# A change to a kernel

A Trainium2 kernel in raw Bass. Each change is traced through the code before it is run; then its result is given, and at the end why.

## The inputs

From the reference program:

~~~python
kernel_name = 'mk_conv_preact_d1_conv_nchw256_r2_446599'
~~~

The reference program's inputs, by name, type and shape:

~~~text
x: float32 [8, 128, 32, 32]
L0_conv_wih_d: float32 [384, 128]
L0_conv_whh_d: float32 [384, 128]
L0_conv_cw_d: float32 [128, 128, 3]
L0_conv_cb_d: float32 [128]
L0_conv_wih_u: float32 [384, 128]
L0_conv_whh_u: float32 [384, 128]
L0_conv_cw_u: float32 [128, 128, 3]
L0_conv_cb_u: float32 [128]
L0_conv_wih_l: float32 [384, 128]
L0_conv_whh_l: float32 [384, 128]
L0_conv_cw_l: float32 [128, 128, 3]
L0_conv_cb_l: float32 [128]
L0_conv_wih_r: float32 [384, 128]
L0_conv_whh_r: float32 [384, 128]
L0_conv_cw_r: float32 [128, 128, 3]
L0_conv_cb_r: float32 [128]
L0_conv_w_comb: float32 [128, 512]
L0_conv_b_comb: float32 [128]
~~~

## The kernel

This version passes the check below.

~~~python
import concourse.bass as bass
import concourse.mybir as mybir
B, C, H, W = 8, 128, 32, 32
GROUPS = 32
GROUP_C = C // GROUPS
LINE = W
STEPS = H
COLS = B * LINE
PAD = LINE + 2
SPACE = H * W
DIRS = 3
GATES = 3
TAPS = 3
DIR_BLOCKS = 2 * GATES + TAPS
BLOCKS = DIRS + DIRS * DIR_BLOCKS
SETS = 2 * DIRS + 1
EPS = 1e-5
ACT_SCALE = 512.0
W_TOP = 2.0 ** 14
LEAST_SUM = 2.0 ** -100
HI, LO = 0, 1
COMB = DIRS
OUT_COLS = 512
STAT_ROWS = OUT_COLS // W
STATS_B = SPACE // OUT_COLS
CHUNK_ROWS = OUT_COLS // (B * W)
CHUNKS = H // CHUNK_ROWS
STORE_CHUNKS = 2
CONV_BANK = (0, 1, 1)
STORE_ROWS = STORE_CHUNKS * CHUNK_ROWS
RING = 6
COMB_SET = SETS - 1
ACT_IMAGES = (1, 4)
STRIP_COLS = 8
FRAME, STRIP, SECOND, CORE = range(4)
SET_GROUPS = ((0, 4), (4, SETS))
UNROLLED = 15
FRONT_WARM, CHAIN_WARM, TURN_WARM, LAST_WARM = 12, 4, 2, 7
class Cells:
    def __init__(self, rows, cols):
        self.rows, self.cols = slice(*rows), slice(*cols)
    def meets(self, rows, cols):
        return (self.rows.start < rows.stop and rows.start < self.rows.stop
                and self.cols.start < cols.stop and cols.start < self.cols.stop)
def ring_pieces(i):
    lo, end, width = 2 * i, H - 2 * i, W - 2 * i
    columns = [Cells((lo, end), (col, col + 1)) for col in (width - 1, width - 2)]
    rows = [Cells((row, row + 1), (0, width - 2)) for row in (lo, end - 1, lo + 1, end - 2)]
    return columns + rows
RINGS = H // 4
FIRST_ROWS = [Cells((row, row + 1), (0, W)) for row in (0, H - 1, 1, H - 2)]
FIRST_COLS = [Cells((2, H - 2), (col, col + 1)) for col in (W - 1, W - 2)]
SECOND_RING = ring_pieces(1)
AHEAD_PIECES = FIRST_ROWS + FIRST_COLS + SECOND_RING[0:3]
def pieces_of_blocks():
    found = {(1, 1): SECOND_RING[3:4], (1, 2): SECOND_RING[4:5], (2, 0): SECOND_RING[5:6]}
    for i in range(2, RINGS):
        for n, cells in enumerate(ring_pieces(i)):
            found.setdefault(divmod(2 * DIRS * i - 5 + n, DIRS), []).append(cells)
    return found
SPLIT_IN_BLOCK = pieces_of_blocks()
PIECES = AHEAD_PIECES + [cells for block in sorted(SPLIT_IN_BLOCK) for cells in SPLIT_IN_BLOCK[block]]
def pieces_until(rows, cols):
    return max(n + 1 for n, cells in enumerate(PIECES) if cells.meets(rows, cols))
POOL_UNITS = ("in 0", "rec 0", "conv 0", "in 1")
DVE_UNITS = ("conv 1", "rec 1", "in 2", "conv 2", "rec 2", "comb")
UNITS = POOL_UNITS + DVE_UNITS
COMB_BLOCK = UNROLLED - 1, 2
SECOND_ON_ACT = {(1, 2): (6,), (2, 0): (7,), (2, 1): (4,), (2, 2): (5,)}
SECOND_ON_DVE = {(1, 1): (0,), (1, 2): (1,), (2, 0): (2,), (2, 1): (3,)}
CORE_ON_ACT = {(3,0): (0,), (3,1): (1,), (3,2):(2,), (4,0): (3,), (4,1):(4,), (4,2):(5,), (5,1):(6,), (5,2):(7,)}
CORE_ON_DVE = {}
def images_of(table):
    return tuple(b for block in sorted(table) for b in table[block])
NORMED_ON_DVE = ((0, 1, 2, 3, 4), (0, 1, 2, 3, 4, 5), images_of(SECOND_ON_DVE), images_of(CORE_ON_DVE))
NORMED_ON_ACT = ((5, 6, 7), (6, 7), images_of(SECOND_ON_ACT), images_of(CORE_ON_ACT))
def part_of(cells):
    if cells.rows.stop <= 4 or cells.rows.start >= H - 4:
        return FRAME
    if cells.cols.start >= W - STRIP_COLS:
        return STRIP
    return SECOND if cells.rows.stop <= 8 or cells.rows.start >= H - 8 else CORE
def normed_until(part, tables):
    return sum(len(table) for table in tables[0:part + 1])
def build(nc, x_d, w_d, bias_d, out_d):
    from contextlib import ExitStack
    f32, f16, i32 = mybir.dt.float32, mybir.dt.float16, mybir.dt.int32
    ALU, ACT = mybir.AluOpType, mybir.ActivationFunctionType
    with ExitStack() as ctx:
        def sb(name, shape, dt):
            return ctx.enter_context(nc.sbuf_tensor(name, shape, dt))
        def sem(name):
            return ctx.enter_context(nc.semaphore(name))
        def per_dir(name):
            return [sem(f"{name}_{k}") for k in range(DIRS)]
        ctx_store = sb("ctx_store", [C, DIRS, STEPS, 2, PAD, B], f16)
        x_rows = sb("x_rows", [C, 2, H, W, B], f16)
        x32 = sb("x32", [C, B, H, W], f32)
        w_parts = sb("w_parts", [C, 2, BLOCKS, C], f16)
        rz = [sb(f"rz_{k}", [C, 2, COLS], f32) for k in range(DIRS)]
        npre = [sb(f"npre_{k}", [C, COLS], f32) for k in range(DIRS)]
        nval = [sb(f"nval_{k}", [C, COLS], f32) for k in range(DIRS)]
        hval = [sb(f"hval_{k}", [C, COLS], f32) for k in range(DIRS)]
        context = [sb(f"context_{k}", [C, PAD, B], f32) for k in range(DIRS)]
        h_parts = [sb(f"h_parts_{k}", [C, 2, COLS], f16) for k in range(DIRS)]
        biases = sb("biases", [C, DIRS + 1], f32)
        abs_sum = sb("abs_sum", [C, SETS], f32)
        pow2 = sb("pow2", [C, SETS], f32)
        w_scale = sb("w_scale", [C, SETS], f32)
        descale = sb("descale", [C, SETS], f32)
        first_sigmoid = sb("first_sigmoid", [C, 1], f32)
        group_avg = sb("group_avg", [C, C], f32)
        unit_diag = sb("unit_diag", [C, C], f32)
        ones = sb("ones", [SETS, C], f32)
        peak = [sb(f"peak_{n}", [SETS, 1], f32) for n in range(2)]
        peak_diag = [sb(f"peak_diag_{n}", [SETS, SETS], f32) for n in range(2)]
        image_sum = sb("image_sum", [C, len(ACT_IMAGES)], f32)
        minus_mean = sb("minus_mean", [C, len(ACT_IMAGES)], f32)
        square_sum = sb("square_sum", [C, len(ACT_IMAGES)], f32)
        stats = sb("stats", [C, B, STATS_B, 6], f32)
        meanvar = sb("meanvar", [C, B, 2], f32)
        gmean = sb("gmean", [C, B], f32)
        dev = sb("dev", [C, B], f32)
        gvar = sb("gvar", [C, B], f32)
        minus_half = sb("minus_half", [C, B], f32)
        x_scale = sb("x_scale", [C, B], f32)
        x_shift = sb("x_shift", [C, B], f32)
        stored = ctx_store[:].rearrange("p k t a l b -> p (k t a l b)")
        half = STEPS // 2 * 2 * PAD * B
        x_norm = stored[:, half:half + 2 * B * SPACE].bitcast(f32) \
            .rearrange("p (e h w o) -> p e h w o", e=B // 2, h=H, o=2)
        w32 = stored[:, 4 * half:4 * half + 2 * BLOCKS * C].bitcast(f32).rearrange("p (n c) -> p n c", n=BLOCKS)
        w_scaled32 = stored[:, half // 2:half // 2 + 2 * len(POOL_UNITS) * GATES * C].bitcast(f32) \
            .rearrange("p (u c) -> p u c", u=len(POOL_UNITS))
        unused = x_rows[:].rearrange("p a h w b -> p a (h w b)")
        magnitudes = unused[:, LO, 0:2 * BLOCKS * C].bitcast(f32).rearrange("p (n c) -> p n c", n=BLOCKS)
        summed = unused[:, HI, :].bitcast(f32).rearrange("p (i h w) -> p i h w", i=2 * len(ACT_IMAGES), h=H)
        y_sb = x_rows[:].rearrange("p a h w b -> p (a h w b)").bitcast(f32) \
            .rearrange("p (n b s) -> p n b s", n=CHUNKS // STORE_CHUNKS, b=B)
        def bank(name):
            return ctx.enter_context(nc.psum_tensor(name, [C, 512], f32))
        rz_bank = [bank(f"rz_bank_{k}") for k in range(DIRS)]
        n_bank = [bank(f"n_bank_{k}") for k in range(DIRS)]
        conv_bank = [bank(f"conv_bank_{i}") for i in range(2)]
        y_bank = [rz_bank[0], n_bank[0], rz_bank[1], n_bank[1], conv_bank[0], conv_bank[1]]
        peak_bank = [conv_bank[0], n_bank[2]]
        avg_bank, var_bank = conv_bank[1], rz_bank[0]
        w_loaded = [sem(f"w_loaded_{k}") for k in range(DIRS + 1)]
        bias_loaded = sem("bias_loaded")
        x_loaded = [sem(f"x_loaded_{b}") for b in range(B)]
        pool_built = sem("pool_built")
        sides_zero = sem("sides_zero")
        stats_done = sem("stats_done")
        aggr_done = sem("aggr_done")
        act_stats = sem("act_stats")
        act_moments = sem("act_moments")
        mean_avg = sem("mean_avg")
        dve_chain = sem("dve_chain")
        top_done = sem("top_done")
        inverse_done = sem("inverse_done")
        descale_done = sem("descale_done")
        spread_done = sem("spread_done")
        var_avg = sem("var_avg")
        var_eps = sem("var_eps")
        pow_done = sem("pow_done")
        x_factor = sem("x_factor")
        x_normed = sem("x_normed")
        x_normed_act = sem("x_normed_act")
        x_hi_done = sem("x_hi_done")
        x_lo_done = sem("x_lo_done")
        x_col_done = sem("x_col_done")
        sum_done = sem("sum_done")
        sums_turned = sem("sums_turned")
        peak_done = sem("peak_done")
        peak_spread = sem("peak_spread")
        scale_done = sem("scale_done")
        w_hi_done = sem("w_hi_done")
        w_scaled = sem("w_scaled")
        w_lo_pool = sem("w_lo_pool")
        w_lo_done = sem("w_lo_done")
        rz_ready = per_dir("rz_ready")
        n_ready = per_dir("n_ready")
        conv_ready = per_dir("conv_ready")
        sig_done = per_dir("sig_done")
        rh_done = per_dir("rh_done")
        npre_done = per_dir("npre_done")
        n_done = per_dir("n_done")
        zn_done = per_dir("zn_done")
        ctx_done = per_dir("ctx_done")
        ctx_hi_done = per_dir("ctx_hi_done")
        ctx_lo_done = per_dir("ctx_lo_done")
        h_done = per_dir("h_done")
        h_hi_done = per_dir("h_hi_done")
        h_lo_done = per_dir("h_lo_done")
        y_ready = sem("y_ready")
        x_biased = sem("x_biased")
        y_summed = sem("y_summed")
        y_stored = sem("y_stored")
        def line(k, step):
            return step if k == 0 else step * -1 + (STEPS - 1)
        def lagged(t, j, lag):
            return (j - lag) % DIRS, t + (j - lag) // DIRS
        def exists(step, last=STEPS - 1):
            return not isinstance(step, int) or 0 <= step <= last
        def is_first(step):
            return isinstance(step, int) and step == 0
        def blocks(eng, block, start):
            for t in range(1, UNROLLED):
                for j in range(DIRS):
                    if (t, j) >= start:
                        block(t, j)
            with eng.Fori(UNROLLED, STEPS - 1) as t:
                for j in range(DIRS):
                    block(t, j)
            for t in (STEPS - 1, STEPS):
                for j in range(DIRS):
                    block(t, j)
        def ahead(eng, *operands):
            for x in operands:
                if isinstance(x, int):
                    continue
                if isinstance(x, bass.AP):
                    eng.lower_ap(x)
                else:
                    eng.compute_val(x)
        def context_lines(k, s, part):
            return ctx_store[:, k, line(k, s), part, :, :].rearrange("p l b -> p (l b)")
        def w_block(part, k, n):
            return w_parts[:, part, DIRS + k * DIR_BLOCKS + n, :]
        def gate_scale(k):
            return descale[:, 2 * k:2 * k + 1]
        def residual(c):
            return x32[:, :, c * CHUNK_ROWS:(c + 1) * CHUNK_ROWS, :].rearrange("p b h w -> p b (h w)")
        def conv_scale(k):
            return descale[:, 2 * k + 1:2 * k + 2]
        def edges(ap):
            return ap.rearrange("p (g r) w -> p g (r w)", r=4)[:, 0:H // 4:H // 4 - 1, :]
        def strip(ap):
            return ap[:, 4:H - 4, W - STRIP_COLS:W]
        def second(ap):
            return ap.rearrange("p (g r) w -> p g r w", r=4)[:, 1:H // 4 - 1:H // 4 - 3, :, 0:W - STRIP_COLS]
        def core(ap):
            return ap[:, 8:H - 8, 0:W - STRIP_COLS]
        def piece(ap, part, cells):
            if cells.rows.stop - cells.rows.start == 1:
                line_of = ap[:, part, cells.rows.start, cells.cols, :]
            else:
                line_of = ap[:, part, cells.rows, cells.cols.start, :]
            return line_of.rearrange("p l (e o) -> p e l o", o=2)
        def piece_in(ap, cells):
            if cells.rows.stop - cells.rows.start == 1:
                return ap[:, :, cells.rows.start, cells.cols, :]
            return ap[:, :, cells.rows, cells.cols.start, :]
        def unit_blocks(unit):
            kind, *k = UNITS[unit].split()
            if kind == "comb":
                return COMB_SET, 0, DIRS
            k = int(k[0])
            first = DIRS + k * DIR_BLOCKS + GATES * ("in", "rec", "conv").index(kind)
            return 2 * k + (kind == "conv"), first, first + GATES
        def merged(ap):
            return ap.rearrange("p n c -> p (n c)")
        block = ctx.enter_context(nc.Block())
        @block.sync
        def _(sp):
            def load_weights(k):
                lo, hi = (DIRS + k * DIR_BLOCKS, DIRS + (k + 1) * DIR_BLOCKS) if k != COMB else (0, DIRS)
                sp.dma_start(w32[:, lo:hi, :], w_d[:, lo * C:hi * C].rearrange("p (n c) -> p n c", c=C)) \
                    .then_inc(w_loaded[k], 16)
            load_weights(0)
            load_weights(1)
            for b in range(B):
                sp.dma_start(x32[:, b, :, :], x_d[b, :, :, :]).then_inc(x_loaded[b], 16)
            for k in (2, COMB):
                load_weights(k)
            sp.dma_start(biases[:], bias_d).then_inc(bias_loaded, 16)
            whole = CHUNKS // STORE_CHUNKS - 1
            for n in range(whole):
                sp.wait_ge(y_summed, STORE_CHUNKS * (n + 1))
                sp.dma_start(out_d[:, :, n * STORE_ROWS:(n + 1) * STORE_ROWS, :]
                             .rearrange("b c h w -> c b (h w)"), y_sb[:, n, :, :]) \
                    .then_inc(y_stored, 16)
            for part in range(STORE_CHUNKS):
                c = STORE_CHUNKS * whole + part
                sp.wait_ge(y_summed, c + 1 + (CHUNK_ROWS - 1 if c == CHUNKS - 1 else 0))
                sp.dma_start(out_d[:, :, c * CHUNK_ROWS:(c + 1) * CHUNK_ROWS, :].rearrange("b c h w -> c b (h w)"),
                             y_sb[:, whole, :, part * CHUNK_ROWS * W:(part + 1) * CHUNK_ROWS * W]) \
                    .then_inc(y_stored, 16)
            sp.wait_ge(y_stored, 16 * (whole + STORE_CHUNKS))
        @block.gpsimd
        def _(pool):
            nc.gpsimd.memset(minus_half[:], -0.5)
            nc.gpsimd.memset(group_avg[:], 1.0 / GROUP_C).then_inc(pool_built, 1)
            groups = group_avg[:].rearrange("p (g c) -> p g c", g=GROUPS)
            pool.wait_ge(pool_built, 1)
            nc.gpsimd.affine_select(out=groups, in_=groups, compare_op=ALU.is_ge, fill=0.0, base=0,
                                    pattern=[[-GROUP_C, GROUPS], [0, GROUP_C]],
                                    channel_multiplier=1).then_inc(pool_built, 1)
            pool.wait_ge(pool_built, 2)
            nc.gpsimd.affine_select(out=groups, in_=groups, compare_op=ALU.is_ge, fill=0.0,
                                    base=GROUP_C - 1, pattern=[[GROUP_C, GROUPS], [0, GROUP_C]],
                                    channel_multiplier=-1).then_inc(pool_built, 1)
            nc.gpsimd.memset(ones[:], 1.0)
            nc.gpsimd.memset(unit_diag[:], 1.0).then_inc(pool_built, 1)
            pool.wait_ge(pool_built, 4)
            nc.gpsimd.affine_select(out=unit_diag[:], in_=unit_diag[:], compare_op=ALU.is_ge, fill=0.0, base=0,
                                    pattern=[[-1, C]], channel_multiplier=1).then_inc(pool_built, 1)
            pool.wait_ge(pool_built, 5)
            nc.gpsimd.affine_select(out=unit_diag[:], in_=unit_diag[:], compare_op=ALU.is_ge, fill=0.0, base=0,
                                    pattern=[[1, C]], channel_multiplier=-1).then_inc(pool_built, 1)
            for k in range(DIRS):
                nc.gpsimd.memset(context[k][:, 0:PAD:PAD - 1, :], 0.0).then_inc(sides_zero, 1)
            pool.wait_ge(scale_done, 1)
            for unit in range(len(POOL_UNITS)):
                n, lo, hi = unit_blocks(unit)
                nc.gpsimd.tensor_tensor(out=w_scaled32[:, unit, :], in0=merged(w32[:, lo:hi, :]),
                                        in1=w_scale[:, n:n + 1].to_broadcast([C, GATES * C]), op=ALU.mult) \
                    .then_inc(w_scaled, 1)
                pool.wait_ge(w_scaled, unit + 1)
                pool.wait_ge(w_hi_done, unit + 1)
                nc.gpsimd.tensor_tensor(out=merged(w_parts[:, LO, lo:hi, :]), in0=w_scaled32[:, unit, :],
                                        in1=merged(w_parts[:, HI, lo:hi, :]), op=ALU.subtract) \
                    .then_inc(w_lo_pool, 1)
            pool.wait_ge(var_eps, 1)
            nc.gpsimd.tensor_tensor(out=x_scale[:], in0=gvar[:], in1=minus_half[:], op=ALU.pow) \
                .then_inc(pow_done, 1)
        @block.scalar
        def _(act):
            act.wait_ge(pool_built, 1)
            nc.scalar.activation(first_sigmoid[:], minus_half[:, 0:1], ACT.Sigmoid)
            moments = [0]
            def moment(instruction):
                moments[0] += 1
                instruction.then_inc(act_moments, 1)
                act.wait_ge(act_moments, moments[0])
            def magnitude_sums(k):
                act.wait_ge(w_loaded[k], 16)
                for n, lo, hi in WEIGHT_SETS[2 * k:2 * k + 2]:
                    nc.scalar.activation(magnitudes[:, lo:hi, :], w32[:, lo:hi, :], ACT.Abs,
                                         accum_out=abs_sum[:, n:n + 1]).then_inc(sum_done, 1)
            def image_moments(b):
                i = ACT_IMAGES.index(b)
                act.wait_ge(x_loaded[b], 16)
                moment(nc.scalar.activation(summed[:, 2 * i, :, :], x32[:, b, :, :], ACT.Identity,
                                            accum_out=image_sum[:, i:i + 1]))
                moment(nc.scalar.activation(minus_mean[:, i:i + 1], image_sum[:, i:i + 1], ACT.Copy,
                                            scale=-1.0 / SPACE))
                nc.scalar.activation(meanvar[:, b, 0:1], minus_mean[:, i:i + 1], ACT.Copy, scale=-1.0) \
                    .then_inc(act_stats, 1)
                moment(nc.scalar.activation(summed[:, 2 * i + 1, :, :], x32[:, b, :, :], ACT.Square,
                                            bias=minus_mean[:, i:i + 1], accum_out=square_sum[:, i:i + 1]))
                nc.scalar.activation(meanvar[:, b, 1:2], square_sum[:, i:i + 1], ACT.Copy, scale=1.0 / SPACE) \
                    .then_inc(act_stats, 1)
            def weights_hi(unit):
                n, lo, hi = unit_blocks(unit)
                act.wait_ge(scale_done, 1 if n < SET_GROUPS[0][1] else 2)
                nc.scalar.activation(w_parts[:, HI, lo:hi, :], w32[:, lo:hi, :], ACT.Copy,
                                     scale=w_scale[:, n:n + 1]).then_inc(w_hi_done, 1)
            def normalise(b, cells):
                act.wait_ge(x_factor, 1)
                nc.scalar.activation(cells(x_norm[:, b // 2, :, :, b % 2]), cells(x32[:, b, :, :]), ACT.Identity,
                                     bias=x_shift[:, b:b + 1], scale=x_scale[:, b:b + 1]) \
                    .then_inc(x_normed_act, 1)
            def x_hi(cells):
                act.wait_ge(x_normed, normed_until(part_of(cells), NORMED_ON_DVE))
                act.wait_ge(x_normed_act, normed_until(part_of(cells), NORMED_ON_ACT))
                nc.scalar.activation(piece(x_rows, HI, cells), piece_in(x_norm, cells), ACT.Copy) \
                    .then_inc(x_hi_done, 1)
            magnitude_sums(0)
            magnitude_sums(1)
            image_moments(ACT_IMAGES[0])
            for unit in range(2):
                weights_hi(unit)
            image_moments(ACT_IMAGES[1])
            for unit in range(2, UNITS.index("in 2")):
                weights_hi(unit)
            for k in (2, COMB):
                magnitude_sums(k)
            for b in NORMED_ON_ACT[FRAME]:
                normalise(b, edges)
            for cells in FIRST_ROWS:
                x_hi(cells)
            act.wait_ge(bias_loaded, 16)
            act.wait_ge(sides_zero, DIRS)
            def gates(k, s):
                act.wait_ge(rz_ready[k], s + 1)
                if is_first(s):
                    nc.scalar.activation(rz[k][:, 1, :], rz_bank[k][:, COLS:2 * COLS],
                                         ACT.Sigmoid, scale=gate_scale(k)).then_inc(sig_done[k], 1)
                else:
                    nc.scalar.activation(rz[k][:].rearrange("p g c -> p (g c)"), rz_bank[k][:],
                                         ACT.Sigmoid, scale=gate_scale(k)).then_inc(sig_done[k], 1)
            def new_value(k, s):
                if is_first(s):
                    act.wait_ge(n_ready[k], 1)
                    nc.scalar.activation(nval[k][:], n_bank[k][:, 0:COLS], ACT.Tanh,
                                         scale=gate_scale(k)).then_inc(n_done[k], 1)
                else:
                    act.wait_ge(npre_done[k], s)
                    nc.scalar.activation(nval[k][:], npre[k][:], ACT.Tanh).then_inc(n_done[k], 1)
            def hidden(k, s):
                act.wait_ge(conv_ready[k], s + 1)
                nc.scalar.activation(hval[k][:], conv_bank[CONV_BANK[k]][:, 0:COLS], ACT.Tanh,
                                     bias=biases[:, k:k + 1], scale=conv_scale(k)).then_inc(h_done[k], 1)
            def context_hi(k, s):
                act.wait_ge(ctx_done[k], s + 1)
                nc.scalar.activation(context_lines(k, s, HI), context[k][:].rearrange("p l b -> p (l b)"),
                                     ACT.Copy, scale=ACT_SCALE).then_inc(ctx_hi_done[k], 1)
            def hidden_hi(k, s):
                act.wait_ge(h_done[k], s + 1)
                nc.scalar.activation(h_parts[k][:, HI, :], hval[k][:], ACT.Copy, scale=ACT_SCALE) \
                    .then_inc(h_hi_done[k], 1)
            def steps(t, j):
                now, nxt, before = lagged(t, j, 0), lagged(t, j, -1), lagged(t, j, 1)
                if isinstance(t, int):
                    for cells in SPLIT_IN_BLOCK.get((t, j), ()):
                        x_hi(cells)
                    if (t, j) == COMB_BLOCK:
                        weights_hi(UNITS.index("comb"))
                if exists(now[1]):
                    ahead(act, now[1], now[1] + 1, line(*now) * (2 * B * PAD))
                    new_value(*now)
                if exists(before[1], STEPS - 2):
                    hidden(*before)
                if exists(nxt[1]):
                    gates(*nxt)
                if exists(now[1]):
                    context_hi(*now)
                if exists(before[1], STEPS - 2):
                    hidden_hi(*before)
                if isinstance(t, int):
                    for b in SECOND_ON_ACT.get((t, j), ()):
                        normalise(b, second)
                    for b in CORE_ON_ACT.get((t, j), ()):
                        normalise(b, core)
            def opening():
                gates(0, 0)
                new_value(0, 0)
                gates(1, 0)
                new_value(1, 0)
                weights_hi(UNITS.index("in 2"))
                normalise(6, strip)
                normalise(7, strip)
                hidden(0, 0)
                hidden_hi(0, 0)
                x_hi(FIRST_COLS[0])
                weights_hi(UNITS.index("conv 2"))
                hidden(1, 0)
                hidden_hi(1, 0)
                gates(0, 1)
                x_hi(FIRST_COLS[1])
                gates(2, 0)
                new_value(2, 0)
                weights_hi(UNITS.index("rec 2"))
                new_value(0, 1)
                context_hi(2, 0)
                gates(1, 1)
                x_hi(SECOND_RING[0])
                context_hi(0, 1)
                x_hi(SECOND_RING[1])
                hidden(2, 0)
                hidden_hi(2, 0)
                x_hi(SECOND_RING[2])
            opening()
            blocks(act, steps, (1, 1))
            for c in range(CHUNKS):
                nc.scalar.activation(residual(c), residual(c), ACT.Identity,
                                     bias=biases[:, DIRS:DIRS + 1]).then_inc(x_biased, 1)
        @block.vector
        def _(dve):
            chained = [0]
            def chain(instruction):
                chained[0] += 1
                instruction.then_inc(dve_chain, 1)
                dve.wait_ge(dve_chain, chained[0])
            counted = [0]
            def image_stats(b):
                dve.wait_ge(x_loaded[b], 16)
                for i in range(STATS_B):
                    rows = slice(i * STAT_ROWS, (i + 1) * STAT_ROWS)
                    nc.vector.bn_stats(out=stats[:, b, i, :],
                                       in_=x32[:, b, rows, :].rearrange("p h w -> p (h w)")) \
                        .then_inc(stats_done, 1)
                counted[0] += STATS_B
                dve.wait_ge(stats_done, counted[0])
                nc.vector.bn_aggr(out=meanvar[:, b, :], in_=stats[:, b, :, :].rearrange("p i s -> p (i s)")) \
                    .then_inc(aggr_done, 1)
            def spread():
                dve.wait_ge(mean_avg, 1)
                chain(nc.vector.tensor_tensor(out=dev[:], in0=meanvar[:, :, 0], in1=avg_bank[:, 0:B],
                                              op=ALU.subtract))
                chain(nc.vector.tensor_tensor(out=dev[:], in0=dev[:], in1=dev[:], op=ALU.mult))
                nc.vector.tensor_tensor(out=dev[:], in0=dev[:], in1=meanvar[:, :, 1],
                                        op=ALU.add).then_inc(spread_done, 1)
                nc.vector.tensor_copy(gmean[:], avg_bank[:, 0:B])
            def variance():
                dve.wait_ge(var_avg, 1)
                nc.vector.tensor_scalar(gvar[:], var_bank[:, 0:B], EPS, ACT_SCALE ** -2, ALU.add,
                                        ALU.mult).then_inc(var_eps, 1)
            def shift():
                dve.wait_ge(pow_done, 1)
                nc.vector.scalar_tensor_tensor(x_shift[:], gmean[:], -1.0, x_scale[:],
                                               ALU.mult, ALU.mult).then_inc(x_factor, 1)
            def normalise(b, cells):
                nc.vector.tensor_scalar(cells(x_norm[:, b // 2, :, :, b % 2]), cells(x32[:, b, :, :]),
                                        gmean[:, b:b + 1], x_scale[:, b:b + 1],
                                        ALU.subtract, ALU.mult).then_inc(x_normed, 1)
            lo_count = [0]
            def x_lo(cells):
                lo_count[0] += 1
                dve.wait_ge(x_hi_done, lo_count[0])
                nc.vector.tensor_tensor(out=piece(x_rows, LO, cells), in0=piece_in(x_norm, cells),
                                        in1=piece(x_rows, HI, cells),
                                        op=ALU.subtract).then_inc(x_lo_done, 1)
            def weights_lo(unit):
                n, lo, hi = unit_blocks(unit)
                dve.wait_ge(w_hi_done, unit + 1)
                nc.vector.scalar_tensor_tensor(merged(w_parts[:, LO, lo:hi, :]), merged(w32[:, lo:hi, :]),
                                               w_scale[:, n:n + 1], merged(w_parts[:, HI, lo:hi, :]),
                                               ALU.mult, ALU.subtract).then_inc(w_lo_done, 1)
            def sets_peak(n):
                sets = SET_GROUPS[n][1] - SET_GROUPS[n][0]
                dve.wait_ge(sums_turned, n + 1)
                chain(nc.vector.tensor_reduce(peak[n][0:sets, :], peak_bank[n][0:sets, 0:C],
                                              mybir.AxisListType.X, ALU.max))
                nc.vector.tensor_scalar(peak_diag[n][0:sets, 0:sets], unit_diag[0:sets, 0:sets],
                                        peak[n][0:sets, :], LEAST_SUM, ALU.mult, ALU.max) \
                    .then_inc(peak_done, 1)
            def weight_scales(n):
                sets = slice(*SET_GROUPS[n])
                count = sets.stop - sets.start
                dve.wait_ge(peak_spread, n + 1)
                nc.vector.tensor_scalar(pow2[:, sets].bitcast(i32), peak_bank[n][:, C:C + count].bitcast(i32),
                                        0x7F800000, None, ALU.bitwise_and).then_inc(top_done, 1)
                if n == 1:
                    x_lo(FIRST_ROWS[1])
                dve.wait_ge(top_done, n + 1)
                nc.vector.reciprocal(w_scale[:, sets], pow2[:, sets]).then_inc(inverse_done, 1)
                nc.vector.tensor_scalar(descale[:, sets], pow2[:, sets], 1.0 / (W_TOP * ACT_SCALE), None,
                                        ALU.mult).then_inc(descale_done, 1)
                if n == 1:
                    x_lo(FIRST_ROWS[2])
                dve.wait_ge(inverse_done, n + 1)
                nc.vector.tensor_scalar(w_scale[:, sets], w_scale[:, sets], W_TOP, None, ALU.mult) \
                    .then_inc(scale_done, 1)
            image_stats(0)
            sets_peak(0)
            weight_scales(0)
            for b in (2, 3, 5, 6, 7):
                image_stats(b)
            spread()
            weights_lo(UNITS.index("conv 1"))
            variance()
            sets_peak(1)
            weights_lo(UNITS.index("rec 1"))
            shift()
            for b in NORMED_ON_DVE[FRAME]:
                normalise(b, edges)
            for b in NORMED_ON_DVE[STRIP][0:2]:
                normalise(b, strip)
            x_lo(FIRST_ROWS[0])
            weight_scales(1)
            x_lo(FIRST_ROWS[3])
            normalise(NORMED_ON_DVE[STRIP][2], strip)
            def lines(ap):
                return ap.rearrange("p (l b) -> p l b", b=B)
            def blend(k, s):
                zh, z = rz[k][:, 0, :], rz[k][:, 1, :]
                dve.wait_ge(n_done[k], s + 1)
                if is_first(s):
                    dve.wait_ge(sig_done[k], 1)
                    nc.vector.scalar_tensor_tensor(context[k][:, 1:1 + LINE, :], lines(z), 1.0, lines(nval[k][:]),
                                                   ALU.subtract, ALU.mult, reverse0=True).then_inc(ctx_done[k], 1)
                else:
                    nc.vector.scalar_tensor_tensor(nval[k][:], z, 1.0, nval[k][:], ALU.subtract,
                                                   ALU.mult).then_inc(zn_done[k], 1)
                    dve.wait_ge(zn_done[k], s)
                    nc.vector.tensor_tensor(out=context[k][:, 1:1 + LINE, :], in0=lines(zh),
                                            in1=lines(nval[k][:]), op=ALU.subtract).then_inc(ctx_done[k], 1)
            def reset_hidden(k, s):
                dve.wait_ge(sig_done[k], s + 1)
                dve.wait_ge(n_ready[k], s + 1)
                nc.vector.scalar_tensor_tensor(npre[k][:], n_bank[k][:, COLS:2 * COLS], gate_scale(k),
                                               rz[k][:, 0, :], ALU.mult, ALU.mult).then_inc(rh_done[k], 1)
            def context_hi(k, s):
                dve.wait_ge(ctx_done[k], s + 1)
                nc.vector.tensor_scalar(context_lines(k, s, HI), context[k][:].rearrange("p l b -> p (l b)"),
                                        ACT_SCALE, None, ALU.mult).then_inc(ctx_hi_done[k], 1)
            def context_lo(k, s):
                dve.wait_ge(ctx_hi_done[k], s + 1)
                nc.vector.scalar_tensor_tensor(
                    context_lines(k, s, LO), context[k][:].rearrange("p l b -> p (l b)"), ACT_SCALE,
                    context_lines(k, s, HI), ALU.mult, ALU.subtract).then_inc(ctx_lo_done[k], 1)
            def tanh_argument(k, s):
                dve.wait_ge(rh_done[k], s)
                nc.vector.scalar_tensor_tensor(npre[k][:], n_bank[k][:, 0:COLS], gate_scale(k),
                                               npre[k][:], ALU.mult, ALU.add).then_inc(npre_done[k], 1)
            def hidden_lo(k, s):
                dve.wait_ge(h_hi_done[k], s + 1)
                nc.vector.scalar_tensor_tensor(h_parts[k][:, LO, :], hval[k][:], ACT_SCALE,
                                               h_parts[k][:, HI, :], ALU.mult,
                                               ALU.subtract).then_inc(h_lo_done[k], 1)
            def z_times_h(k):
                nc.vector.tensor_tensor(out=rz[k][:, 0, :], in0=rz[k][:, 1, :], in1=hval[k][:], op=ALU.mult)
            def steps(t, j):
                now, nxt, before = lagged(t, j, 0), lagged(t, j, -1), lagged(t, j, 1)
                if exists(now[1]):
                    ahead(dve, now[1] + 1, context_lines(*now, HI), context_lines(*now, LO))
                    blend(*now)
                if isinstance(t, int):
                    for cells in SPLIT_IN_BLOCK.get((t, j), ()):
                        x_lo(cells)
                    for b in SECOND_ON_DVE.get((t, j), ()):
                        normalise(b, second)
                    for b in CORE_ON_DVE.get((t, j), ()):
                        normalise(b, core)
                    if (t, j) == COMB_BLOCK:
                        weights_lo(UNITS.index("comb"))
                if exists(nxt[1]):
                    reset_hidden(*nxt)
                if exists(now[1]):
                    context_lo(*now)
                if exists(nxt[1]):
                    tanh_argument(*nxt)
                if exists(before[1], STEPS - 2):
                    hidden_lo(*before)
                if exists(nxt[1]):
                    z_times_h(nxt[0])
            def opening():
                blend(0, 0)
                context_hi(0, 0)
                blend(1, 0)
                context_lo(0, 0)
                context_hi(1, 0)
                context_lo(1, 0)
                normalise(3, strip)
                normalise(4, strip)
                normalise(5, strip)
                hidden_lo(0, 0)
                weights_lo(UNITS.index("in 2"))
                x_lo(FIRST_COLS[0])
                hidden_lo(1, 0)
                weights_lo(UNITS.index("conv 2"))
                reset_hidden(0, 1)
                tanh_argument(0, 1)
                x_lo(FIRST_COLS[1])
                blend(2, 0)
                z_times_h(0)
                blend(0, 1)
                context_lo(2, 0)
                weights_lo(UNITS.index("rec 2"))
                reset_hidden(1, 1)
                context_lo(0, 1)
                tanh_argument(1, 1)
                x_lo(SECOND_RING[0])
                x_lo(SECOND_RING[1])
                hidden_lo(2, 0)
                z_times_h(1)
                x_lo(SECOND_RING[2])
            dve.wait_ge(sides_zero, DIRS)
            opening()
            blocks(dve, steps, (1, 1))
            def sum_rows(c, first, end):
                start = c % STORE_CHUNKS * CHUNK_ROWS
                nc.vector.scalar_tensor_tensor(
                    y_sb[:, c // STORE_CHUNKS, :, (start + first) * W:(start + end) * W],
                    y_bank[(c + first) % RING][:, 0:(end - first) * W * B].rearrange("p (s b) -> p b s", b=B),
                    descale[:, COMB_SET:COMB_SET + 1],
                    x32[:, :, c * CHUNK_ROWS + first:c * CHUNK_ROWS + end, :].rearrange("p b h w -> p b (h w)"),
                    ALU.mult, ALU.add).then_inc(y_summed, 1)
            for c in range(CHUNKS - 1):
                dve.wait_ge(y_ready, c + 1)
                dve.wait_ge(x_biased, c + 1)
                sum_rows(c, 0, CHUNK_ROWS)
            dve.wait_ge(x_biased, CHUNKS)
            for row in range(CHUNK_ROWS):
                dve.wait_ge(y_ready, CHUNKS + row)
                sum_rows(CHUNKS - 1, row, row + 1)
        @block.tensor
        def _(pe):
            def lines(ap):
                return ap.rearrange("p (l b) -> p l b", b=B)
            def turn_sums(n):
                first, end = SET_GROUPS[n]
                pe.wait_ge(sum_done, end)
                nc.tensor.matmul(peak_bank[n][0:end - first, 0:C], abs_sum[:, first:end], unit_diag[:],
                                 start=True, stop=True).then_inc(sums_turned, 1)
            def spread_peaks(n):
                first, end = SET_GROUPS[n]
                pe.wait_ge(peak_done, n + 1)
                nc.tensor.matmul(peak_bank[n][:, C:C + end - first], ones[0:end - first, :],
                                 peak_diag[n][0:end - first, 0:end - first], start=True, stop=True) \
                    .then_inc(peak_spread, 1)
            def warm(products):
                for _ in range(products):
                    nc.tensor.matmul(rz_bank[2][:], w_block(HI, 0, 0),
                                     merged(w_parts[:, HI, DIRS:DIRS + OUT_COLS // C, :]),
                                     start=True, stop=True, skip_group_check=True)
            pe.wait_ge(pool_built, 6)
            turn_sums(0)
            spread_peaks(0)
            pe.wait_ge(w_hi_done, 2)
            warm(FRONT_WARM)
            pe.wait_ge(aggr_done, B - len(ACT_IMAGES))
            pe.wait_ge(act_stats, 2 * len(ACT_IMAGES))
            nc.tensor.matmul(avg_bank[:, 0:B], group_avg[:], meanvar[:, :, 0],
                             start=True, stop=True).then_inc(mean_avg, 1)
            warm(CHAIN_WARM)
            pe.wait_ge(spread_done, 1)
            nc.tensor.matmul(var_bank[:, 0:B], group_avg[:], dev[:],
                             start=True, stop=True).then_inc(var_avg, 1)
            turn_sums(1)
            warm(TURN_WARM)
            spread_peaks(1)
            warm(CHAIN_WARM)
            pe.wait_ge(x_factor, 1)
            warm(LAST_WARM)
            def passes(out, k, n, parts, hi_or_lo, start=False, stop=False):
                last = nc.tensor.matmul(out, w_block(HI, k, n), parts(hi_or_lo), start=start,
                                        stop=stop and hi_or_lo == LO, skip_group_check=True)
                if hi_or_lo == HI:
                    last = nc.tensor.matmul(out, w_block(LO, k, n), parts(HI), start=False, stop=False,
                                            skip_group_check=True)
                return last
            def unit_ready(unit):
                if unit in POOL_UNITS:
                    pe.wait_ge(w_lo_pool, POOL_UNITS.index(unit) + 1)
                else:
                    pe.wait_ge(w_lo_done, DVE_UNITS.index(unit) + 1)
            def input_products(k, s):
                first = is_first(s)
                def x_parts(part):
                    if k == 2:
                        return x_rows[:, part, :, line(k, s), :]
                    return x_rows[:, part, line(k, s), :, :]
                if isinstance(s, int) and s < UNROLLED:
                    if k == 2:
                        column = line(k, s)
                        needed = pieces_until(slice(0, H), slice(column, column + 1))
                    else:
                        needed = pieces_until(slice(line(k, s), line(k, s) + 1), slice(0, W))
                    if first:
                        unit_ready(f"in {k}")
                        pe.wait_ge(x_hi_done, needed)
                    else:
                        pe.wait_ge(x_lo_done, needed)
                ahead(pe, s, x_parts(HI), x_parts(LO))
                if not first:
                    pe.wait_ge(sig_done[k], s)
                halves = [lines(rz_bank[k][:, gate * COLS:(gate + 1) * COLS]) for gate in range(2)]
                if first:
                    passes(halves[1], k, 1, x_parts, HI, start=True)
                    pe.wait_ge(x_lo_done, needed)
                    passes(halves[1], k, 1, x_parts, LO, stop=True).then_inc(rz_ready[k], 1)
                else:
                    for gate in range(2):
                        passes(halves[gate], k, gate, x_parts, HI, start=gate == 0)
                        passes(halves[gate], k, gate, x_parts, LO)
                if isinstance(s, int) and s == 1:
                    pe.wait_ge(n_done[k], 1)
                elif not first:
                    pe.wait_ge(npre_done[k], s - 1)
                passes(lines(n_bank[k][:, 0:COLS]), k, 2, x_parts, HI, start=True)
                last = passes(lines(n_bank[k][:, 0:COLS]), k, 2, x_parts, LO, stop=first)
                if first:
                    last.then_inc(n_ready[k], 1)
            def hidden_products(k, s):
                def parts(part):
                    return h_parts[k][:, part, :]
                pe.wait_ge(h_hi_done[k], s)
                for gate in range(2):
                    passes(rz_bank[k][:, gate * COLS:(gate + 1) * COLS], k, GATES + gate, parts, HI)
                pe.wait_ge(h_lo_done[k], s)
                for gate in range(2):
                    last = passes(rz_bank[k][:, gate * COLS:(gate + 1) * COLS], k, GATES + gate, parts, LO,
                                  stop=gate == 1)
                last.then_inc(rz_ready[k], 1)
                passes(n_bank[k][:, COLS:2 * COLS], k, GATES + 2, parts, HI)
                passes(n_bank[k][:, COLS:2 * COLS], k, GATES + 2, parts, LO, stop=True) \
                    .then_inc(n_ready[k], 1)
            def convolution(k, s):
                out = lines(conv_bank[CONV_BANK[k]][:, 0:COLS])
                def tap_lines(part, tap):
                    return ctx_store[:, k, line(k, s), part, tap:tap + LINE, :]
                ahead(pe, s + 1, *(tap_lines(part, tap) for part in (HI, LO) for tap in range(TAPS)))
                pe.wait_ge(ctx_hi_done[k], s + 1)
                if k == 2:
                    pe.wait_ge(h_done[1], s + 1)
                elif not is_first(s):
                    pe.wait_ge(h_done[2 if k == 1 else 0], s)
                for part in (HI, LO):
                    if part == LO:
                        pe.wait_ge(ctx_lo_done[k], s + 1)
                    for tap in range(TAPS):
                        last = passes(out, k, 2 * GATES + tap,
                                      lambda p: tap_lines(p, tap), part,
                                      start=part == HI and tap == 0, stop=tap == TAPS - 1)
                last.then_inc(conv_ready[k], 1)
            def chunk_part(c, k, first=0, end=CHUNK_ROWS):
                rows = slice(c * CHUNK_ROWS + first, c * CHUNK_ROWS + end)
                out = y_bank[(c + first) % RING][:, 0:(end - first) * W * B] \
                    .rearrange("p (h w b) -> p h w b", h=end - first, b=B)
                def ctx_part(p):
                    if k == 2:
                        cells = slice(1 + rows.start, 1 + rows.stop)
                        return ctx_store[:, 2, :, p, cells, :].rearrange("p w h b -> p h w b")
                    return ctx_store[:, k, rows, p, 1:1 + LINE, :]
                nc.tensor.matmul(out, w_parts[:, HI, k, :], ctx_part(HI), start=k == 0, stop=False,
                                 skip_group_check=True)
                nc.tensor.matmul(out, w_parts[:, LO, k, :], ctx_part(HI), start=False, stop=False,
                                 skip_group_check=True)
                return nc.tensor.matmul(out, w_parts[:, HI, k, :], ctx_part(LO), start=False,
                                        stop=k == DIRS - 1, skip_group_check=True)
            def steps(t, j):
                k, s = lagged(t, j, 2)
                if exists(s, STEPS - 2):
                    convolution(k, s)
                if j == 2 and isinstance(t, int) and t == STEPS - 1:
                    unit_ready("comb")
                    pe.wait_ge(npre_done[0], STEPS - 1)
                    pe.wait_ge(ctx_lo_done[0], STEPS)
                    for c in (0, 1):
                        chunk_part(c, 0)
                k, s = lagged(t, j, 0)
                if is_first(t - 1) and j == 2:
                    unit_ready("rec 2")
                if exists(s):
                    hidden_products(k, s)
                k, s = lagged(t, j, -1)
                if exists(s):
                    input_products(k, s)
            def opening():
                input_products(0, 0)
                input_products(1, 0)
                input_products(0, 1)
                unit_ready("conv 0")
                convolution(0, 0)
                unit_ready("conv 1")
                convolution(1, 0)
                unit_ready("rec 0")
                input_products(1, 1)
                hidden_products(0, 1)
                input_products(2, 0)
                unit_ready("rec 1")
                hidden_products(1, 1)
                input_products(2, 1)
                unit_ready("conv 2")
                convolution(2, 0)
            opening()
            blocks(pe, steps, (1, 2))
            pe.wait_ge(npre_done[1], STEPS - 1)
            for c in (2, 3):
                chunk_part(c, 0)
            for k in range(DIRS):
                pe.wait_ge(h_done[k], STEPS - 1)
            for c in (4, 5):
                chunk_part(c, 0)
            pe.wait_ge(ctx_lo_done[1], STEPS)
            for c in range(RING):
                chunk_part(c, 1)
            pe.wait_ge(ctx_lo_done[2], STEPS)
            for c in range(RING):
                chunk_part(c, 2).then_inc(y_ready, 1)
            for c in range(RING, CHUNKS - 1):
                pe.wait_ge(y_summed, c - RING + 1)
                for k in range(DIRS):
                    last = chunk_part(c, k)
                last.then_inc(y_ready, 1)
            c = CHUNKS - 1
            for row in range(CHUNK_ROWS):
                pe.wait_ge(y_summed, c + row - RING + 1)
                for k in range(DIRS):
                    last = chunk_part(c, k, row, row + 1)
                last.then_inc(y_ready, 1)
def _weight_sets():
    sets = []
    for k in range(DIRS):
        first = DIRS + k * DIR_BLOCKS
        conv = first + 2 * GATES
        sets += [(2 * k, first, conv), (2 * k + 1, conv, first + DIR_BLOCKS)]
    return sets + [(COMB_SET, 0, DIRS)]
WEIGHT_SETS = _weight_sets()
def kernel(**inputs):
    import numpy as np
    import concourse.bacc as bacc
    from concourse.bass_utils import run_bass_kernel_spmd
    blocks = [np.asarray(inputs["L0_conv_w_comb"]).T.reshape(DIRS + 1, C, C)[:DIRS]
              .transpose(1, 0, 2).reshape(C, DIRS * C)]
    for d in ("d", "u", "r"):
        blocks.append(np.asarray(inputs[f"L0_conv_wih_{d}"]).T)
        blocks.append(np.asarray(inputs[f"L0_conv_whh_{d}"]).T)
        blocks.append(np.asarray(inputs[f"L0_conv_cw_{d}"]).transpose(1, 2, 0).reshape(C, TAPS * C))
    arrays = {
        "x": np.ascontiguousarray(inputs["x"]),
        "weights": np.ascontiguousarray(np.concatenate(blocks, axis=1)),
        "biases": np.ascontiguousarray(np.stack(
            [np.asarray(inputs[n]) for n in ("L0_conv_cb_d", "L0_conv_cb_u", "L0_conv_cb_r", "L0_conv_b_comb")],
            axis=1)),
    }
    nc = bacc.Bacc("TRN2", target_bir_lowering=False, num_devices=1)
    aps = [nc.dram_tensor(f"{n}_dram", a.shape, mybir.dt.from_np(a.dtype), kind="ExternalInput").ap()
           for n, a in arrays.items()]
    out = nc.dram_tensor("out_dram", (B, C, H, W), mybir.dt.float32, kind="ExternalOutput").ap()
    build(nc, *aps, out)
    return run_bass_kernel_spmd(nc, [{f"{n}_dram": a for n, a in arrays.items()}], core_ids=[0]).results[0]["out_dram"]
~~~

## The check

Each version is built for the chip and then run in the instruction-level simulator with its race detector on. The run must end, and the outputs must be finite and agree with the reference within bounds. A version can fail by a data race, a semaphore race, a deadlock, NaN or inf, wrong values, a read of memory that it has not written, or a refusal by the build. The simulator fills memory that was never written with NaN and refuses most reads of bytes that still belong to an earlier tile. The race detector takes semaphore waits and drains, with what follows from them, as order. Queue order serves between TensorE's matmuls and transposes, except in the row-tile case below; on another engine it does not order a compute instruction's write after an earlier compute instruction's read, whatever the distance. It also counts as data races, when nothing orders them, two engines on one PSUM bank and 32-partition quadrant, reads included; two matmuls from different row tiles of one tiling mode into one bank and quadrant; and two Pool instructions in which different Q7 cores both read or both write the same 16 partitions, the cores being counted from each operand's start partition. A wait on an engine's compute instruction covers its earlier compute instructions. Most reads of SBUF or PSUM bytes last written under another tensor's name are refused, padding included.

## Change 1, to the kernel above

~~~diff
--- before.py
+++ after.py
@@ -30,7 +30,8 @@
 STORE_ROWS = STORE_CHUNKS * CHUNK_ROWS
 RING = 6
 COMB_SET = SETS - 1
-ACT_IMAGES = (1, 4)
+ACT_IMAGES = (1, 5)
+HALVED_IMAGES = (6, 7)
 STRIP_COLS = 8
 FRAME, STRIP, SECOND, CORE = range(4)
 SET_GROUPS = ((0, 4), (4, SETS))
@@ -147,7 +148,7 @@
         avg_bank, var_bank = conv_bank[1], rz_bank[0]
         w_loaded = [sem(f"w_loaded_{k}") for k in range(DIRS + 1)]
         bias_loaded = sem("bias_loaded")
-        x_loaded = [sem(f"x_loaded_{b}") for b in range(B)]
+        x_loaded = [[sem(f"x_loaded_{b}_{i}") for i in range(STATS_B if b in HALVED_IMAGES else 1)] for b in range(B)]
         pool_built = sem("pool_built")
         sides_zero = sem("sides_zero")
         stats_done = sem("stats_done")
@@ -270,7 +271,9 @@
             load_weights(0)
             load_weights(1)
             for b in range(B):
-                sp.dma_start(x32[:, b, :, :], x_d[b, :, :, :]).then_inc(x_loaded[b], 16)
+                for i, loaded in enumerate(x_loaded[b]):
+                    rows = slice(i * H // len(x_loaded[b]), (i + 1) * H // len(x_loaded[b]))
+                    sp.dma_start(x32[:, b, rows, :], x_d[b, :, rows, :]).then_inc(loaded, 16)
             for k in (2, COMB):
                 load_weights(k)
             sp.dma_start(biases[:], bias_d).then_inc(bias_loaded, 16)
@@ -340,7 +343,7 @@
                                          accum_out=abs_sum[:, n:n + 1]).then_inc(sum_done, 1)
             def image_moments(b):
                 i = ACT_IMAGES.index(b)
-                act.wait_ge(x_loaded[b], 16)
+                act.wait_ge(x_loaded[b][0], 16)
                 moment(nc.scalar.activation(summed[:, 2 * i, :, :], x32[:, b, :, :], ACT.Identity,
                                             accum_out=image_sum[:, i:i + 1]))
                 moment(nc.scalar.activation(minus_mean[:, i:i + 1], image_sum[:, i:i + 1], ACT.Copy,
@@ -369,10 +372,10 @@
             magnitude_sums(0)
             magnitude_sums(1)
             image_moments(ACT_IMAGES[0])
-            for unit in range(2):
+            for unit in range(4):
                 weights_hi(unit)
             image_moments(ACT_IMAGES[1])
-            for unit in range(2, UNITS.index("in 2")):
+            for unit in range(4, UNITS.index("in 2")):
                 weights_hi(unit)
             for k in (2, COMB):
                 magnitude_sums(k)
@@ -475,8 +478,9 @@
                 dve.wait_ge(dve_chain, chained[0])
             counted = [0]
             def image_stats(b):
-                dve.wait_ge(x_loaded[b], 16)
                 for i in range(STATS_B):
+                    if i < len(x_loaded[b]):
+                        dve.wait_ge(x_loaded[b][i], 16)
                     rows = slice(i * STAT_ROWS, (i + 1) * STAT_ROWS)
                     nc.vector.bn_stats(out=stats[:, b, i, :],
                                        in_=x32[:, b, rows, :].rearrange("p h w -> p (h w)")) \
@@ -546,7 +550,7 @@
             image_stats(0)
             sets_peak(0)
             weight_scales(0)
-            for b in (2, 3, 5, 6, 7):
+            for b in (2, 3, 4, 6, 7):
                 image_stats(b)
             spread()
             weights_lo(UNITS.index("conv 1"))
~~~

### Trace

**Step 1. The diff by hunk.**
- Constants: `ACT_IMAGES` goes from (1, 4) to (1, 5), and `HALVED_IMAGES = (6, 7)` is new.
- Semaphores: `x_loaded` becomes a list of lists, one inner semaphore for b = 0..5 and two for b = 6, 7.
- SP: one DMA per inner semaphore, into row slices of `x32[:, b]`.
- ACT `image_moments`: waits on `x_loaded[b][0]`.
- ACT order: `weights_hi` for units 0..3 before the second image's moments, then from unit 4.
- DVE `image_stats`: the load wait moves inside the loop over i.
- DVE image list: (2, 3, 4, 6, 7).

**Step 2. Which images have statistics, and do the counts match?** DVE runs `image_stats(0)` and then 2, 3, 4, 6, 7. ACT runs 1 and 5. The union is 0..7, each once. Each DVE image gives one `aggr_done`, six in all; PE waits `B - len(ACT_IMAGES)` = 6. ACT gives two `act_stats` per image, four in all; PE waits 4. All eight columns of `meanvar` are therefore written before the `mean_avg` matmul and before `spread()` reads columns 0 and 1.

**Step 3. Row slices.** For b = 6 the inner length is 2, so i = 0 gives `slice(0, 16)` and i = 1 gives `slice(16, 32)`. For b = 0 the length is 1, so `slice(0, 32)`. Source `x_d[b, :, rows, :]` is [128, 16, 32], and the destination has the same shape. Both sides have 128 as the slowest dimension, and the transfer reaches 16 on its own semaphore; the Trainium skill's DMA page says only the full 16 means that the data has landed. No two transfers share one of these semaphores, so partial counts cannot mix. In bytes, each half writes 2 KiB per partition, disjoint from the other half.

**Step 4. Do the DVE waits cover each half?** `STATS_B` = 1024 // 512 = 2 and `STAT_ROWS` = 512 // 32 = 16. For b = 6, i = 0 waits `x_loaded[6][0]` and reads rows 0..15; i = 1 waits `x_loaded[6][1]` and reads rows 16..31. The boundaries equal those of the DMA. For b = 2, i = 0 waits `x_loaded[2][0]`, which covers the whole image; for i = 1 the test `1 < 1` is false, and the earlier wait stands. `counted` rises by 2 per image: 2 after image 0, 6 after image 3, 12 after image 7. `stats_done` rises by the same number and only DVE increments it, so `bn_aggr` sees both pieces.

**Step 5. Are both load semaphores of 6 and 7 seen by every other reader?** ACT reads images 6 and 7 in `normalise(b, edges)`, after `act.wait_ge(x_factor, 1)`. `x_factor` is incremented by DVE's `shift()`, which stands after all the `image_stats` calls and so after both half waits. ACT's later strip, second and core reads follow the same wait. The halves are covered.

**Step 6. Image 4, formerly awaited by ACT.** DVE now waits `x_loaded[4][0]` itself and later normalises edges and strip of 4. ACT normalises 4 in `SECOND_ON_ACT[(2, 1)]` and `CORE_ON_ACT[(4, 1)]`, behind `x_factor`. Covered.

**Step 7. Image 5, formerly awaited by DVE.** DVE reads it in the opening, `normalise(5, strip)`, with no load wait of its own. The chain is ACT's `act.wait_ge(x_loaded[5][0], 16)`, its `act_stats` increments, PE's `act_stats` ≥ 4, the `mean_avg` increment, and `dve.wait_ge(mean_avg, 1)` in `spread()`. All of it precedes the strip. Index [0] is enough because 5 is not in `HALVED_IMAGES`; neither is 1.

**Step 8. Scratch of `image_moments`.** `ACT_IMAGES.index(5)` is 1, so `summed[:, 2]` and `summed[:, 3]` are written, with `image_sum[:, 1:2]`. The `summed` view has 8192 fp16 = 4096 fp32 = 4 images of 1024, so index 3 is in bounds. Each `moment` increments `act_moments` and waits for it, giving 1..6 over both images; the reads of `minus_mean` and `square_sum` are therefore fenced. Later `x_hi` writes of `x_rows` HI come after those waits.

**Step 9. ACT reorder: could it deadlock?** Units 0..3 are "in 0", "rec 0", "conv 0", "in 1", with sets 0, 0, 1, 2, all below 4, so each waits `scale_done` ≥ 1. That comes from `weight_scales(0)`, which needs `peak_spread` 1, `peak_done` 1, `sums_turned` 1 and `sum_done` 4. ACT issues those four sums in `magnitude_sums(0)` and `(1)` before anything moved. DVE needs only image 0 beforehand. DVE does not wait on image 5 before giving `scale_done` 1. No cycle.

**Step 10. Consumers of `w_hi_done`.** Unit order is still 0, 1, 2, 3, 4, 5, so the count n still means units below n. PE waits 2 before `warm`, which reads blocks 3..6; units 0 and 1 cover blocks 3..8. Pool waits `unit + 1` for 0..3, and the increments come sooner. DVE's `weights_lo("conv 1")` waits 5 and "rec 1" waits 6; ACT issues both after image 5's moments. Those moments need only the load and ACT's own increments. "rec 1" has set 2 as well. No wait points back at DVE.

**Step 11. Does moving the conversions earlier overwrite live bytes?** `w_parts` is its own tensor. `magnitudes` lies in `x_rows` LO, 7680 of 8192 fp16; `summed` lies in HI. `w32` begins at 4 · 8704 = 34816, while `x_norm` ends at 8704 + 16384 = 25088 and `w_scaled32` ends at 4352 + 3072 = 7424. There is no overlap with the moved reads.

**Step 12. In-place residual at the end.** ACT writes `x32` in `residual(c)`. Its last earlier readers are the normalisations, and ACT has waited on the `x_normed` counts in `x_hi`; DVE's `bn_stats` of image 4 precede them, and ACT's own moments of image 5 were awaited through `act_moments`. Ordered.

**Step 13. Names and resources.** The nested comprehension uses `b`, `i`, `STATS_B` and `HALVED_IMAGES`, all defined. Two semaphores are added to roughly a hundred, against the 256 on the core, of which some are reserved. Every use of `x_loaded` now indexes an inner list: SP, `image_moments`, `image_stats`. No SBUF grows. Image 5's mean and variance come from sum and centred squares in fp32, as for image 1, so values stay at rounding level.

**Step 14. Weighing.** No fault was found. The riskiest new access is DVE's read of image 5 without its own load wait, closed by `dve.wait_ge(mean_avg, 1)` after PE's `act_stats` wait. Next is the second half of images 6 and 7, closed by `dve.wait_ge(x_loaded[b][i], 16)`. The forecast is that the version passes.

Verdict before the run: it passes the check (chance of passing: 96 in 100).

### Result

The version passed the check.

## Why change 1 passed

A near version failed with a semaphore race:

~~~text
SemaphoreRace: DVE (I-943) waits for semaphore $112 x_loaded_7 >= 16, which can be met by SP (I-61) (incremented it to 16) and also by SP (I-62) (incremented it to 32): on hardware the wait may pass after either.
~~~

From that version to this one:

~~~diff
--- before.py
+++ after.py
@@ -32,4 +32,5 @@
 COMB_SET = SETS - 1
 ACT_IMAGES = (1, 5)
+HALVED_IMAGES = (6, 7)
 STRIP_COLS = 8
 FRAME, STRIP, SECOND, CORE = range(4)
@@ -148,5 +149,5 @@
         w_loaded = [sem(f"w_loaded_{k}") for k in range(DIRS + 1)]
         bias_loaded = sem("bias_loaded")
-        x_loaded = [sem(f"x_loaded_{b}") for b in range(B)]
+        x_loaded = [[sem(f"x_loaded_{b}_{i}") for i in range(STATS_B if b in HALVED_IMAGES else 1)] for b in range(B)]
         pool_built = sem("pool_built")
         sides_zero = sem("sides_zero")
@@ -270,9 +271,8 @@
             load_weights(0)
             load_weights(1)
-            for b in range(B - 1):
-                sp.dma_start(x32[:, b, :, :], x_d[b, :, :, :]).then_inc(x_loaded[b], 16)
-            for i in range(STATS_B):
-                rows = slice(i * STAT_ROWS, (i + 1) * STAT_ROWS)
-                sp.dma_start(x32[:, B - 1, rows, :], x_d[B - 1, :, rows, :]).then_inc(x_loaded[B - 1], 16)
+            for b in range(B):
+                for i, loaded in enumerate(x_loaded[b]):
+                    rows = slice(i * H // len(x_loaded[b]), (i + 1) * H // len(x_loaded[b]))
+                    sp.dma_start(x32[:, b, rows, :], x_d[b, :, rows, :]).then_inc(loaded, 16)
             for k in (2, COMB):
                 load_weights(k)
@@ -344,5 +344,5 @@
             def image_moments(b):
                 i = ACT_IMAGES.index(b)
-                act.wait_ge(x_loaded[b], 16)
+                act.wait_ge(x_loaded[b][0], 16)
                 moment(nc.scalar.activation(summed[:, 2 * i, :, :], x32[:, b, :, :], ACT.Identity,
                                             accum_out=image_sum[:, i:i + 1]))
@@ -480,5 +480,6 @@
             def image_stats(b):
                 for i in range(STATS_B):
-                    dve.wait_ge(x_loaded[b], 16 * (i + 1) if b == B - 1 else 16)
+                    if i < len(x_loaded[b]):
+                        dve.wait_ge(x_loaded[b][i], 16)
                     rows = slice(i * STAT_ROWS, (i + 1) * STAT_ROWS)
                     nc.vector.bn_stats(out=stats[:, b, i, :],
~~~

Images 6 and 7 now arrive by two DMAs each, and DVE starts `bn_stats` on the first half before waiting for the second. That was the easiest place to break.

In the near version both halves of image 7 used `.then_inc(x_loaded[B - 1], 16)`, and the first half waited for 16. The message names it: the wait on `x_loaded_7 >= 16` "can be met by SP (I-61) … and also by SP (I-62)". Nothing had DVE's first wait pass before the second DMA was issued, and nothing ordered the second DMA's increment after the first's. The Trainium skill's DMA page gives the hardware reason: up to 16 engines finish independently, so a second transfer's early increments can fill the count while the first is unfinished. It asks for one semaphore per in-flight slot.

This version builds an inner list in `x_loaded`, and SP does `.then_inc(loaded, 16)` on a separate semaphore per half. DVE runs `dve.wait_ge(x_loaded[b][i], 16)` before reading rows 0..15 or 16..31, exactly the DMA's slices. For whole images `if i < len(x_loaded[b])` skips only the second wait, which the first already covers.

Images 4 and 5 swapped engines. DVE's later read of 5 rests on ACT's load wait, PE's `act_stats` wait and `dve.wait_ge(mean_avg, 1)`.

The trace in hindsight. The forecast was right. Steps 3 and 4 decided it: one semaphore per half, full 16 each, and DVE's rows equal to the DMA's rows. Step 3 named the partial-count hazard that the near version met.

Step 10 is false in "No wait points back at DVE": `weights_hi` for units 4 and 5 has `act.wait_ge(scale_done, 1)`, and DVE makes that increment in `weight_scales(0)`. It is issued before DVE waits for either unit, so no cycle forms.

The pass settles the doubt over the reordered conversions and over image 5 having no load wait on DVE, as far as the simulator goes; the chip was not run. No step rested on left-out lines.

To carry over. When one load is split so that a consumer may start on the first part, check that each DMA in flight has its own semaphore, and that each wait for 16 guards exactly the rows read next. A cumulative 16, 32 on a shared semaphore does not tell the parts apart, unless the second part's increment is ordered after the first wait or after the first part's increment.
